# A change to a kernel

A Trainium2 kernel in raw Bass. Each change is traced through the code before it is run; then its result is given, and at the end why.

## The kernel

This version passes the check below. Parts that the changes do not touch are left out, as marked.

~~~python
from contextlib import ExitStack
import concourse.bass as bass
import numpy as np
from concourse import mybir
F32 = mybir.dt.float32
ALU = mybir.AluOpType
ACT = mybir.ActivationFunctionType
AX = mybir.AxisListType
P = 128
S = 64
XY = S * S
C = 32
L = 4
KY = 12
KX = 24
B = 32
QB = 4
NQ = B // QB
NSUB = XY // 512
BN_EPS = 1e-5
def fourier_constants():
# ... lines 22 to 26 left out
    fy = np.zeros((2, S, KY, 2, 2))
    for a in range(2):
        fy[a, :, :, a, 0] = np.cos(ay)
        fy[a, :, :, a, 1] = -np.sin(ay)
    fx = np.zeros((S, 2, 2, KX, 2))
    re = np.stack([np.cos(ax), np.sin(ax)], 1)
    im = np.stack([-np.sin(ax), np.cos(ax)], 1)
    fx[:, :, 0, :, 0] = re
    fx[:, :, 0, :, 1] = im
    fx[:, :, 1, :, 0] = -im
    fx[:, :, 1, :, 1] = re
    ix = np.zeros((2, KX, 2, 2, S, 2))
    for a in range(2):
        ix[a, :, 0, a, :, 0] = np.cos(ax).T
        ix[a, :, 1, a, :, 0] = -np.sin(ax).T
        ix[a, :, 0, a, :, 1] = np.sin(ax).T
        ix[a, :, 1, a, :, 1] = np.cos(ax).T
    wgt = np.where(ky == 0, 1.0, 2.0)[:, None] / XY
    iy = np.zeros((4, KY, 2, 4, S))
    for a in range(4):
        iy[a, :, 0, a] = wgt * np.cos(ay).T
        iy[a, :, 1, a] = -wgt * np.sin(ay).T
    f = np.float32
    return {
        "fy": fy.reshape(2 * S, KY * 4).astype(f),
        "fx": fx.reshape(2 * S, 4 * KX).astype(f),
        "ix": ix.reshape(4 * KX, 4 * S).astype(f),
        "iy": iy.reshape(8 * KY, 4 * S).astype(f),
    }
def fourier_operator(nc, barrier, ps, x, y_img, d, step0):
# ... lines 57 to 59 left out
    def sem(n):
        own.append(ctx.enter_context(nc.semaphore(n)))
        return own[-1]
    V = sb("V", [P, NQ, XY])
    XS = sb("XS", [P, KY, KX // 2, 2, B])
    W = sb("W", [P, KY, KX // 2, C])
    stage = sb("stage", [P, 4608])
    fy = sb("fy", [P, 4 * KY])
    fx = sb("fx", [P, 4 * KX])
    ix = sb("ix", [4 * KX, 4 * S])
    iy = sb("iy", [8 * KY, 4 * S])
    ident = sb("ident", [P, P])
    avg4 = sb("avg4", [P, P])
    lift = sb("lift", [P, P])
# ... lines 74 to 77 left out
    qcol = sb("qcol", [P, QB])
    qone = sb("qone", [P, QB])
    qb = sb("qb", [QB, 2])
    VB = [stage[:, 512 * k:512 * (k + 1)].rearrange("p (t n) -> p t n", n=P) for k in range(3)]
    Y1 = stage[:, 1536:1536 + 1536].rearrange("p (k n) -> p k n", n=P)
    T1 = stage[:, 3072:3072 + 1536].rearrange("p (k n) -> p k n", n=P)
    O = stage[:].rearrange("p (q k m) -> p q k m", q=NQ, k=KY)
    xs_flat = XS[:].rearrange("p k x s b -> p (k x s b)")
    T2 = [xs_flat[0:4 * KX, 768 * k:768 * (k + 1)].rearrange("p (k n) -> p k n", n=P) for k in range(2)]
    G = xs_flat[:, 3072:3072 + 1536].rearrange("p (x m) -> p x m", m=2 * KY)
    G2 = [xs_flat[0:8 * KY, 4608 + 2048 * k:4608 + 2048 * (k + 1)].rearrange("p (j n) -> p j n", n=P)
          for k in range(2)]
# ... lines 90 to 96 stand in the diff
    s_v = sem("fno_v_ready")
    s_tr = sem("fno_v_turned"); s_vb = sem("fno_vb_ready")
    s_f1 = sem("fno_f1"); s_y1 = sem("fno_y1_ready")
    s_t1p = sem("fno_y1_turned"); s_t1 = sem("fno_t1_ready")
    s_f2 = sem("fno_f2"); s_xa = sem("fno_xs_by_act"); s_xd = sem("fno_xs_by_dve")
    s_mix = sem("fno_mixed"); s_oa = sem("fno_o_by_act"); s_od = sem("fno_o_by_dve")
    s_t2p = sem("fno_o_turned"); s_t2 = sem("fno_t2_ready")
    s_gp = sem("fno_gp"); s_g = sem("fno_g_ready")
    s_g2p = sem("fno_g_turned"); s_g2 = sem("fno_g2_ready")
    s_sum = sem("fno_summed"); s_vw = sem("fno_v_written"); s_st = sem("fno_stats")
    s_bn = sem("fno_bn_dve"); s_bnp = sem("fno_bn_pe"); s_bna = sem("fno_bn_act"); s_scale = sem("fno_scale")
    s_q = sem("fno_q"); s_qv = sem("fno_q_copied"); s_qc = sem("fno_q_col")
    scale, shift = agg[:, 8:9], agg[:, 9:10]
# ... lines 110 to 128 stand in the diff
                sp.dma_start(pv[c, k, :], d[name]).then_inc(s_const, 16)
            sp.dma_start(qone[c, b:b + 1], d["q_w"]).then_inc(s_const, 16)
# ... lines 131 to 136 stand in the diff
            sp.dma_start(V[QB:QB + 3, q0:q1, :], d["grid"].unsqueeze(1).broadcast_to([3, n, XY])).then_inc(s_rows, 16)
            sp.dma_start(V[QB + 3:C, q0:q1, :], d["zero"].unsqueeze(1).broadcast_to([C - QB - 3, n, XY])).then_inc(s_rows, 16)
        v_rows(0, NQ - 1)
        sp.wait_ge(s_xr, NQ)
        v_rows(NQ - 1, NQ)
        barrier(sp, step0 + 1)
        for l in range(L - 1):
            barrier(sp, step0 + 2 + 3 * l)
            layer_weights(l + 1)
            barrier(sp, step0 + 3 + 3 * l)
            conv_weights(l + 1)
            barrier(sp, step0 + 4 + 3 * l)
        barrier(sp, step0 + 2 + 3 * (L - 1))
        barrier(sp, step0 + 3 + 3 * (L - 1))
# ... lines 151 to 157 stand in the diff
    def pe_forward(pe, n0, nq, source, first):
        def turn(t):
            q, s = divmod(t, NSUB)
            if not first:
                pe.wait_ge(s_v, NSUB * (n0 - 1) + t + 1)
            if not first or t >= 3:
                pe.wait_ge(s_vb, NSUB * n0 + t - 2)
            for j in range(4):
                piece = slice(512 * s + P * j, 512 * s + P * (j + 1))
                mm = pe.transpose(ps[:, t % 3, P * j:P * (j + 1)], source[:, q, piece], ident[:])
            mm.then_inc(s_tr, 1)
        def along_y(t):
# ... lines 170 to 173 left out
            for j in range(4):
                c = 48 * (4 * k + j)
                mm = pe.matmul(ps[:, 3 + t // 2 % 2, c:c + 48], VB[t % 3][:, j, :], fy[:], start=True, stop=True)
            mm.then_inc(s_f1, 1)
        def turn_y1(q, g):
# ... lines 179 to 183 left out
            for j in range(4):
                mm = pe.transpose(ps[:, 5 + g, P * j:P * (j + 1)], Y1[:, 4 * g + j, :], ident[:])
            mm.then_inc(s_t1p, 1)
        def along_x(q):
            pe.wait_ge(s_t1, (n0 + q + 1) * 3)
            for j in range(KY):
                mm = pe.matmul(ps[:, 5 + j // 4, 96 * (j % 4):96 * (j % 4) + 96], T1[:, j, :], fx[:], start=True, stop=True)
            mm.then_inc(s_f2, 1)
        for t in range(NSUB * (nq + 1)):
            q, s = divmod(t - NSUB, NSUB)
            if t < NSUB * nq:
                turn(t)
# ... lines 196 to 199 left out
            if t >= NSUB * nq + 2 and not first:
                keep_clock(pe, 0, 1)
            if q >= 0 and s == 7:
                along_x(q)
        if not first:
            keep_clock(pe, 0, 6)
    def y1_view(q_sub):
        return Y1.rearrange("p k (t m) -> p t k m", m=4)[:, 8 * q_sub:8 * (q_sub + 1)]
    def xs_parts():
        return [(b, h, c) for b in range(QB) for h in range(2) for c in range(2)]
    def xs_copy(op, q, b, h, c, bank=5):
        src = ps[C * b:C * (b + 1), bank:bank + 3, 0:384].rearrange("p g (k m) -> p g k m", k=4)[:, :, :, 48 * c + 24 * h:48 * c + 24 * h + 24]
        r = 64 * h + 32 * c
        dst = XS[r:r + 32].rearrange("p (g k) x s b -> p g k (x s) b", g=3)[:, :, :, :, QB * q + b]
        return op(dst, src)
    def act_copy(dst, src):
        return nc.scalar.activation(dst, src, ACT.Copy)
    def act_forward(act, n0, nq, first):
# ... lines 218 to 231 left out
        for t in range(-4, NSUB * (nq + 1) + 3):
# ... lines 233 to 237 left out
            if not first and q >= 0 and s < 3:
                xs(q, slice(3 * s, 3 * s + 3))
    def dve_forward(dve, n0, nq, first):
# ... lines 241 to 249 left out
            nc.vector.tensor_copy(T1[:, 4 * g:4 * g + 4, :].rearrange("p k n -> p (k n)"), ps[:, 5 + g, :]).then_inc(s_t1, 1)
        def xs(q, part):
            dve.wait_ge(s_f2, n0 + q + 1)
            for b, h, c in xs_parts()[8:][part]:
                xs_copy(nc.vector.tensor_copy, q, b, h, c).then_inc(s_xd, 1)
        for t in range(NSUB * (nq + 1) + 3):
            if t < NSUB * nq:
                vb(t)
            q, s = divmod(t - NSUB, NSUB)
            if 0 <= q < nq and 4 <= s <= 6:
                t1(q, s - 4)
            q, s = divmod(t - 2 * NSUB, NSUB)
# ... lines 262 to 267 stand in the diff
                pe.wait_ge(s_xa, 8 * (q - 1))
                pe.wait_ge(s_xd, 8 * (q - 1))
            for g in range(3):
                mm = pe.matmul(ps[:, 5 * (q % 2) + g, 0:384], lifts[:, P * q:P * (q + 1)],
                               FS[:, 384 * g:384 * (g + 1)], start=True, stop=True)
            mm.then_inc(s_xr, 1)
        pe.transpose(ps[:, 3, 0:P], lift[:], ident[:]).then_inc(s_lift, 1)
        pe.wait_ge(s_lay, 16)
        pe.wait_ge(s_liftc, 1)
        pe.matmul(ps[:, 4, 0:P], Y1[:, 0, :], conv[:], start=True, stop=True).then_inc(s_lift, 1)
        keep_clock(pe, 3, 8)
    def act_lift(act):
# ... lines 280 to 287 left out
        act.wait_ge(s_lift, 2)
        act_copy(conv[:], ps[:, 4, 0:P]).then_inc(s_liftc, 1)
    def dve_lift(dve):
        dve.wait_ge(s_f2, 1)
        for g in (1, 2):
            nc.vector.tensor_copy(FS[:, 384 * g:384 * (g + 1)], ps[:, 5 + g, 0:384]).then_inc(s_fs, 1)
        for q in range(NQ):
            dve.wait_ge(s_xr, q + 1)
            for b, h, c in xs_parts()[8:]:
                xs_copy(nc.vector.tensor_copy, q, b, h, c, 5 * (q % 2)).then_inc(s_xd, 1)
    def pe_mix(pe, m):
        for k in range(2, KY, 2):
# ... lines 300 to 305 stand in the diff
                pe.wait_ge(s_od if k % 2 else s_oa, m * 24 + 4 * (k // 2))
            for j in range(KX // 2):
                for h in range(2):
                    mm = pe.matmul(ps[0:C, 4 * (k % 2) + 2 * h + j // 6, 64 * (j % 6):64 * (j % 6) + 64],
                                   W[64 * h:64 * h + 64, k, j, :],
                                   XS[64 * h:64 * h + 64, k, j].rearrange("p s b -> p (s b)"), start=True, stop=True)
            mm.then_inc(s_mix, 1)
    def o_copy(op, k, b):
        src = ps[0:C, 4 * (k % 2):4 * (k % 2) + 4, 0:384].rearrange("p g (m q b) -> p g m q b", q=NQ, b=QB)[:, :, :, :, b]
        dst = O[C * b:C * (b + 1), :, k, :].rearrange("p q (g m) -> p g m q", g=4)
        return op(dst, src)
    def act_mix(act, m):
        for k in range(0, KY, 2):
            act.wait_ge(s_mix, m * KY + k + 1)
            for b in range(QB):
                o_copy(act_copy, k, b).then_inc(s_oa, 1)
    def dve_mix(dve, m):
        for k in range(1, KY, 2):
            dve.wait_ge(s_mix, m * KY + k + 1)
            for b in range(QB):
                o_copy(nc.vector.tensor_copy, k, b).then_inc(s_od, 1)
    def pe_inverse(pe, m):
        def turn_o(q):
            if q:
                pe.wait_ge(s_g2, (m * NQ + q) * 4)
            for g in range(2):
                for j in range(3):
                    k = 6 * g + 2 * j
                    mm = pe.transpose(ps[0:4 * KX, g, P * j:P * (j + 1)], O[:, q, k:k + 2, :].rearrange("p k m -> p (k m)"), ident[:])
                mm.then_inc(s_t2p, 1)
        def along_x(q):
            for g in range(3):
# ... lines 338 to 340 left out
                for j in range(2):
                    mm = pe.matmul(ps[:, 2 + g % 2, 256 * j:256 * (j + 1)], T2[q % 2][:, 2 * g + j, :], ix[:], start=True, stop=True)
                mm.then_inc(s_gp, 1)
        def turn_g(q):
            pe.wait_ge(s_g, (m * NQ + q) * 3 + 3)
            for g in range(4):
# ... lines 347 to 350 left out
                for j in range(4):
                    mm = pe.transpose(ps[0:8 * KY, g % 2, P * j:P * (j + 1)],
                                      G[:, 16 * g + 4 * j:16 * g + 4 * j + 4, :].rearrange("p x m -> p (x m)"), ident[:])
                mm.then_inc(s_g2p, 1)
        def sums(q, s):
# ... lines 356 to 362 left out
            for j in range(2):
                mm = pe.matmul(bank[:, 256 * j:256 * (j + 1)], G2[q % 2][:, 2 * s + j, :], iy[:], start=False, stop=True, skip_group_check=True)
            mm.then_inc(s_sum, 1)
        pe.wait_ge(s_lay, 16 * m + 16)
# ... lines 367 to 376 left out
        keep_clock(pe, 2, 2)
        pe.wait_ge(s_bn, 5 * m + 1)
        pe.matmul(ps[:, 0, 0:1], avg4[:], agg[:, 0:1], start=True, stop=True).then_inc(s_bnp, 1)
        pe.wait_ge(s_bn, 5 * m + 3)
        pe.matmul(ps[:, 1, 0:1], avg4[:], agg[:, 3:4], start=True, stop=True).then_inc(s_bnp, 1)
        keep_clock(pe, 2, 3)
    def dve_inverse(dve, m):
# ... lines 384 to 408 left out
        mean, var, dev, sq = agg[:, 0:1], agg[:, 1:2], agg[:, 2:3], agg[:, 3:4]
# ... lines 410 to 413 left out
        nc.vector.scalar_tensor_tensor(sq, dev, dev, var, ALU.mult, ALU.add).then_inc(s_bn, 1)
# ... lines 415 to 426 left out
    s_scl = sem("fno_scl")
    def act_inverse(act, m):
        def g(q):
            for g in range(3):
# ... lines 431 to 434 left out
                dst = G.rearrange("p x (k r) -> p k x r", r=2)[:, 4 * g:4 * g + 4]
                nc.scalar.activation(dst, src, ACT.Copy).then_inc(s_g, 1)
# ... lines 437 to 439 left out
            act.activation(V[:, q, 512 * s:512 * (s + 1)], ps[:, 4 + t % 4, :], ACT.Identity, bias=wb_col[:]).then_inc(s_vw, 1)
        act.wait_ge(s_const, 16 * NDMA)
        nc.scalar.copy(wb_col[:], pv[:, 0, bass.ds(m, 1)]).then_inc(s_wb, 1)
        g(0)
        act.wait_ge(s_wb, m + 1)
        for q in range(NQ):
            for s in range(NSUB):
                vw(q, s)
                if q + 1 < NQ and s == 2:
                    g(q + 1)
        act.wait_ge(s_bn, 5 * m + 4)
        nc.scalar.activation(agg[:, 5:6], agg[:, 4:5], ACT.Sqrt).then_inc(s_bna, 1)
# ... lines 452 to 459 stand in the diff
        with pe.Fori(0, L - 1) as l:
            pe_mix(pe, l)
            barrier(pe, step0 + 2 + 3 * l)
            pe_inverse(pe, l)
            barrier(pe, step0 + 3 + 3 * l)
            pe_forward(pe, NQ * l + 1, NQ, V, False)
            barrier(pe, step0 + 4 + 3 * l)
        pe_mix(pe, L - 1)
        barrier(pe, step0 + 2 + 3 * (L - 1))
        pe_inverse(pe, L - 1)
        barrier(pe, step0 + 3 + 3 * (L - 1))
        pe.wait_ge(s_qc, 2)
        pe.matmul(ps[0:QB, 4, 0:1], qone[:], agg[:, 9:10], start=True, stop=True).then_inc(s_q, 1)
        for t in range(NQ * NSUB):
# ... lines 474 to 476 left out
            pe.matmul(ps[0:QB, t % 4, :], qcol[:], V[:, q, 512 * s:512 * (s + 1)], start=True, stop=True).then_inc(s_q, 1)
    def scalar_program(act):
# ... lines 479 to 486 left out
            act.wait_ge(s_scale, l + 1)
            act_forward(act, NQ * l + 1, NQ, False)
            barrier(act, step0 + 4 + 3 * l)
        act_mix(act, L - 1)
        barrier(act, step0 + 2 + 3 * (L - 1))
        act_inverse(act, L - 1)
        barrier(act, step0 + 3 + 3 * (L - 1))
        act.wait_ge(s_q, 1)
        act.activation(qb[:, 1:2], ps[0:QB, 4, 0:1], ACT.Identity, bias=qb[:, 0:1]).then_inc(s_qc, 1)
        act.wait_ge(s_qc, 3)
        for t in range(NQ * NSUB):
            q, s = divmod(t, NSUB)
# ... lines 499 to 507 stand in the diff
        with dve.Fori(0, L - 1) as l:
            dve_mix(dve, l)
            barrier(dve, step0 + 2 + 3 * l)
            dve_inverse(dve, l)
            barrier(dve, step0 + 3 + 3 * l)
            dve_forward(dve, NQ * l + 1, NQ, False)
            barrier(dve, step0 + 4 + 3 * l)
        dve_mix(dve, L - 1)
        barrier(dve, step0 + 2 + 3 * (L - 1))
        dve_inverse(dve, L - 1)
        barrier(dve, step0 + 3 + 3 * (L - 1))
# ... lines 519 to 524 stand in the diff
            for rows in (slice(C, 2 * C), slice(2 * C, P)):
                nc.gpsimd.memset(V[rows, part].rearrange("p q n -> p (q n)"), 0.0).then_inc(s_vzero, 1)
    return ctx, dict(sync=sync_program, tensor=tensor_program, scalar=scalar_program, vector=vector_program,
                     gpsimd=gpsimd_program), step0 + 3 * L, own
# ... lines 529 to 534 stand in the diff
WEIGHTS = 8192
class Names:
    pass
def signals(nc, ctx, tag, names):
    return [ctx.enter_context(nc.semaphore(f"{tag}_{n}")) for n in names]
def wait_apart(eng, m, *waits):
    waits = [(sem, eng.snap(value)) for sem, value in waits]
    eng.wait_ge(m.weights, 16)
    for sem, value in waits:
        eng.wait_ge(sem, value)
def pair(t, n, w=ROW):
    return t[:, bass.ds(n * w, w)]
def bcast(ap, w):
    return ap.unsqueeze(2).broadcast_to(list(ap.shape) + [w])
def rolled(m, s, nth, nprep, steps, before=lambda: None, values=None):
    def program(eng):
# ... lines 551 to 557 stand in the diff
                for v in values(it):
                    eng.wait_ge(m.weights, v)
            for step in steps:
                for k in range(2):
                    step(eng, 2 * it + k, k)
    return program
def layer_norm(nc, m, j, eps=LN_EPS, src=None):
    s = m.ln
    src = m.H if src is None else src
    h3, xc3, sq3 = (t[:].rearrange("p (n d) -> p n d", d=D) for t in (src, m.XC, m.SQ))
    def vector(dve):
        nc.vector.tensor_reduce(m.msum[:], h3, AX.X, ALU.add).then_inc(s.dve, 1)
        dve.wait_ge(s.dve, 5 * j + 1)
        nc.vector.tensor_scalar(m.mean[:], m.msum[:], 1.0 / D, None, ALU.mult).then_inc(s.dve, 1)
        dve.wait_ge(s.dve, 5 * j + 2)
        nc.vector.tensor_tensor(xc3, h3, bcast(m.mean[:], D), ALU.subtract).then_inc(s.dve, 1)
        dve.wait_ge(s.square, j + 1)
        nc.vector.tensor_reduce(m.ssq[:], sq3, AX.X, ALU.add).then_inc(s.dve, 1)
        dve.wait_ge(s.dve, 5 * j + 4)
        nc.vector.tensor_scalar(m.var[:], m.ssq[:], 1.0 / D, eps, ALU.mult, ALU.add).then_inc(s.dve, 1)
    def scalar(act):
        act.wait_ge(s.dve, 5 * j + 3)
        nc.scalar.activation(m.SQ[:], m.XC[:], ACT.Square).then_inc(s.square, 1)
# ... lines 581 to 587 stand in the diff
    sb = lambda n, s: work.enter_context(nc.sbuf_tensor("att_" + n, s, F32))
    s = Names()
    (s.prep, s.xn, s.turned, s.xt, s.proj, s.qk, s.v, s.scores, s.centred, s.probs, s.turnedp, s.pt,
     s.heads, s.ready, s.turnedo, s.ot, s.out, s.free, s.zero) = signals(nc, ctx, "att", (
        "prep", "xn", "turned", "xt", "proj", "qk", "v", "scores", "centred", "probs", "turnedp", "pt",
        "heads", "ready", "turnedo", "ot", "out", "free", "zero"))
    ps, ident, H = m.ps, m.ident, m.H
    wqk = wb("wqk", [P, 2 * D])
    wv = wb("wv", [P, D + 2])
    wo = wb("wo", [P, D])
    L2 = range(2)
    xn = [sb(f"xn{k}", [P, NC, D + 1]) for k in L2]
# ... lines 600 to 612 left out
    def sync(sp):
        sp.wait_ge(s.zero, 3)
        for dst, src in ((wqk, d["att_wqk"]), (wv, d["att_wv"]), (wo, d["att_wo"])):
            m.n_weights += 1
            sp.dma_start(dst[0:D + 1], src).then_inc(m.weights, 16)
    def zero():
        for w in (wqk, wv, wo):
            nc.vector.memset(w[D:P], 0.0).then_inc(s.zero, 1)
    def prep():
        for k in L2:
            nc.vector.memset(xt[k][D:P], 0.0).then_inc(s.prep, 1)
            nc.vector.memset(ot[k][D:P], 0.0).then_inc(s.prep, 1)
            nc.vector.memset(pr[k][:], 0.0).then_inc(s.prep, 1)
            nc.vector.memset(v[k][:, :, D:D + 1], 1.0).then_inc(s.prep, 1)
            nc.vector.memset(xn[k][:, :, D:D + 1], 1.0).then_inc(s.prep, 1)
            nc.vector.memset(o[k][:, :, D:D + 1], 1.0).then_inc(s.prep, 1)
# ... lines 629 to 634 stand in the diff
        pe.wait_ge(s.xn, n + 1)
        for c in range(NC):
            mm = pe.transpose(bank(k, 0)[0:D + 1, P * c:P * (c + 1)], xn[k][:, c, :], ident[:])
        mm.then_inc(s.turned, 1)
    def copy_xt(act, n, k):
        act.wait_ge(s.turned, n + 1)
        nc.scalar.activation(xt[k][0:D + 1].rearrange("p c n -> p (c n)"), bank(k, 0)[0:D + 1, 0:NC * P], ACT.Copy).then_inc(s.xt, 1)
    def project(pe, n, k):
        pe.wait_ge(s.xt, n + 1)
        x = xt[k][:].rearrange("p c n -> p (c n)")
        for j in range(2):
            pe.matmul(bank(k, 1 + j)[0:D, 0:NC * P], wqk[:, D * j:D * (j + 1)], x, start=True, stop=True)
# ... lines 647 to 653 left out
        src = bank(k, 3)[:, 0:(D + 2) * NC].rearrange("p (c e) -> p c e", c=NC)
# ... lines 655 to 666 left out
        src = ps[:, 4 * k:4 * k + 2, :].rearrange("p g (c t) -> p (g c) t", t=256)[:, 0:NC, 0:T]
# ... lines 668 to 671 left out
    def exponent(act, n, k):
        act.wait_ge(s.centred, 2 * n + 2)
        for b in range(2):
            h = slice(D * b, D * (b + 1))
# ... lines 676 to 678 left out
    def turn_probs(pe, n, k):
        pe.wait_ge(s.probs, n + 1)
        for c in range(NC):
            for e in range(NC):
                mm = pe.transpose(bank(k, c)[:, P * e:P * (e + 1)], pr[k][:, c, e, :], ident[:])
# ... lines 684 to 696 left out
        src = bank(k, 3)[:, 0:(D + 1) * NC].rearrange("p (c e) -> p c e", c=NC)
# ... lines 698 to 704 left out
    def turn_out(pe, n, k):
        pe.wait_ge(s.ready, 3 * n + 3)
        for c in range(NC):
            mm = pe.transpose(bank(k, 0)[0:D + 1, P * c:P * (c + 1)], o[k][:, c, :], ident[:])
# ... lines 709 to 720 left out
    return dict(sync=sync, zero=zero,
                tensor=rolled(m, s, nth, NPREP, [turn_x, project, scores, turn_probs, heads, turn_out, project_out]),
                scalar=rolled(m, s, nth, NPREP, [copy_xt, copy_qk, exponent, copy_ot]),
                vector=rolled(m, s, nth, NPREP, [normalise, copy_v, centre, copy_pt, divide, add_out], prep))
def common(nc, ctx):
    sb = lambda n, s: ctx.enter_context(nc.sbuf_tensor(n, s, F32))
    m = Names()
    m.H, m.XC, m.SQ = sb("H", [P, NP * ROW]), sb("XC", [P, NP * ROW]), sb("SQ", [P, NP * ROW])
    N = NP * NC
    m.msum, m.mean, m.ssq, m.var, m.rstd, m.mhalf = (sb(n, [P, N]) for n in ("msum", "mean", "ssq", "var", "rstd", "mhalf"))
# ... lines 731 to 740 left out
    m.ln = Names()
    (m.ln.dve, m.ln.square, m.ln.rstd, m.ln.mhalf, m.ln.twice) = signals(nc, ctx, "ln", (
        "dve", "square", "rstd", "mhalf", "twice"))
    return m
def slices(nc, ctx, work, m, d, nth):
# ... lines 746 to 754 left out
    ps, ident, H = m.ps, m.ident, m.H
    HD, G, HP = 8, 64, 4
# ... lines 757 to 788 left out
    def sync(sp):
        sp.wait_ge(s.zero, 1)
        for dst, src in ((wx, "wx"), (ws, "ws"), (wfx[0:D + 1], "wfx"), (wq, "wqT"), (wk, "wkT"), (wv, "wvT"), (wout, "wout")):
            m.n_weights += 1
            sp.dma_start(dst[:], d["ffn_" + src]).then_inc(m.weights, 16)
# ... lines 794 to 811 left out
    def weights_vector():
# ... lines 813 to 832 left out
        dve.wait_ge(s.wsl, 1)
        dve.wait_ge(s.wslz, 1)
        dve.tensor_copy(wsl[0:D + 1], ps[0:D + 1, 0, :]).then_inc(s.wslc, 1)
        dve.wait_ge(s.wslc, 3)
        dve.tensor_tensor(wsl[D:D + 1], wsl[D:D + 1], rows[D:D + 1, 0:HD * G], ALU.add).then_inc(s.wslc, 1)
        dve.wait_ge(s.wslc, 4)
        dve.tensor_tensor(wsl[0:D + 1], wsl[0:D + 1], t, ALU.mult).then_inc(s.wslc, 2)
        dve.wait_ge(s.wab, 1)
        for b in range(2):
            r = slice(D * b, D * (b + 1))
            dve.tensor_copy(wqk[r, r], ps[r, 1, 0:D]).then_inc(s.wabc, 1)
        dve.tensor_copy(wvo[:], ps[:, 2, 0:HP * D]).then_inc(s.wabc, 1)
# ... lines 845 to 850 stand in the diff
        pe.wait_ge(s.xn, n + 1)
        for c in range(NC):
            mm = pe.transpose(bank(k, 0)[0:D + 1, P * c:P * (c + 1)], xn[k][:, c, :], ident[:])
        mm.then_inc(s.turned, 1)
    def copy_xt(act, n, k):
        act.wait_ge(s.turned, n + 1)
        nc.scalar.activation(xt[k][0:D + 1].rearrange("p c n -> p (c n)"), bank(k, 0)[0:D + 1, 0:NC * P], ACT.Copy).then_inc(s.xt, 1)
    def copy_xb(act, n, k):
        act.wait_ge(s.xn, n + 1)
        for b in range(2):
            r = slice(D * b, D * (b + 1))
            a = nc.scalar.activation(xb[k][r, :, b, 0:D], xn[k][r, :, 0:D], ACT.Copy)
# ... lines 863 to 868 left out
    def centre(dve, n, k):
        src = ps[:, 4 * k + 1:4 * k + 4, :].rearrange("p c (h g) -> p (c h) g", g=G)
        dst = w[k][:].rearrange("p c (h g) -> p (c h) g", g=G)
# ... lines 872 to 874 left out
        nc.vector.tensor_tensor(dst, src, bcast(top[k][:], G), ALU.subtract).then_inc(s.centred, 1)
# ... lines 876 to 895 left out
    def turn_weights(pe, n, k):
        for c in range(NC):
            if c == 2:
                pe.wait_ge(s.wt, 2 * n + 1)
            for hp in range(HP):
                mm = pe.transpose(bank(k, 2 + c % 2)[:, P * hp:P * (hp + 1)], w[k][:, c, P * hp:P * (hp + 1)], ident[:])
# ... lines 902 to 919 left out
    def turn_z(pe, n, k):
        pe.wait_ge(s.zn, 4 * n + 4)
        for b in range(2):
            for hp in range(HP):
                mm = pe.transpose(bank(k, b)[0:D + 1, P * hp:P * (hp + 1)], zn[k][:, b, hp, :], ident[:])
# ... lines 925 to 940 left out
    def slice_qv(pe, n, k):
        pe.wait_ge(s.stc, n + 1)
        pe.matmul(bank(k, 2), wqk[:], st[k][:].rearrange("p h b g -> p (h b g)"), start=True, stop=True)
        for j in range(2):
            r = slice(D * j, D * (j + 1))
# ... lines 946 to 954 left out
    def slice_scores(pe, n, k):
        wait_apart(pe, m, (s.qvc, n + 1))
        for j in range(2):
            r = slice(D * j, D * (j + 1))
# ... lines 959 to 964 left out
        src = bank(k, 1).rearrange("p (m g) -> p m g", g=G)
# ... lines 966 to 969 left out
    def exponent_slices(act, n, k):
        act.wait_ge(s.sd, 2 * n + 2)
        for j in range(2):
            r = slice(D * j, D * (j + 1))
# ... lines 974 to 976 left out
    def turn_probs(pe, n, k):
        pe.wait_ge(s.probs, n + 1)
        for hp in range(HP):
            for b in range(2):
                q = 2 * hp + b
                mm = pe.transpose(bank(k, 2 + q // 4)[:, P * (q % 4):P * (q % 4 + 1)], pr[k][:, hp, b, :], ident[:])
# ... lines 983 to 993 left out
    def divide(dve, n, k):
        src = ps[:, 4 * k:4 * k + 2, 0:(D + 1) * 4].rearrange("p a (m e) -> p a m e", m=4)
# ... lines 996 to 999 left out
        dst = ow[k][:].rearrange("p (a h) b e -> p a (h b) e", a=2)
        for a in range(2):
            nc.vector.tensor_tensor(dst[:, a], src[:, a, :, 0:D], bcast(rv[:, a, :], D), ALU.mult).then_inc(s.own, 1)
# ... lines 1003 to 1018 left out
    r = lambda steps, before=lambda: None: rolled(m, s, nth, NPREP, steps, before)
# ... lines 1020 to 1026 left out
class Link:
    def __init__(self, eng, sem, base):
        self.eng, self.sem, self.base, self.n = eng, sem, base, 0
    def __call__(self, instruction):
        self.n += 1
        instruction.then_inc(self.sem, 1)
        self.eng.wait_ge(self.sem, self.base + self.n)
def experts(nc, ctx, work, m, d, nth):
# ... lines 1035 to 1041 left out
    ps, ident, H = m.ps, m.ident, m.H
    E, HID = 8, 128
    N = NP * NC
# ... lines 1045 to 1053 left out
    XTA = sb("XTA", [P, NP * NC * P])
# ... lines 1055 to 1071 left out
    def sync(sp):
        sp.wait_ge(s.zero, 2)
        for dst, src in ((gb, "moe_gb"), (wr, "moe_wr"), (w1[0:D + 1], "moe_w1"), (w2, "moe_w2")):
            m.n_weights += 1
            sp.dma_start(dst[:], d[src]).then_inc(m.weights, 16)
# ... lines 1077 to 1079 left out
        m.n_weights += 1
        sp.dma_start(iota[:], d["iota8"].broadcast_to([P, E])).then_inc(m.weights, 16)
    def zero():
        nc.vector.memset(b2[:], 0.0).then_inc(s.zero, 1)
        nc.vector.memset(w1[D:P], 0.0).then_inc(s.zero, 1)
    def prep():
        for k in L2:
            nc.vector.memset(xn[k][:, :, D:D + 1], 1.0).then_inc(s.prep, 1)
            nc.vector.memset(xt[k][D:D + 1], 1.0).then_inc(s.prep, 1)
            nc.vector.memset(wp[k][:], 0.0).then_inc(s.prep, 1)
        nc.vector.memset(m.junk[:], 0.0).then_inc(s.free, 2)
        nc.vector.memset(m.junk2[:], 0.0).then_inc(s.free2, 2)
# ... lines 1092 to 1097 stand in the diff
        pe.wait_ge(s.xn, n + 1)
        for c in range(NC):
            mm = pe.transpose(ps[0:D + 1, k, P * c:P * (c + 1)], xn[k][:, c, :], ident[:])
        mm.then_inc(s.turned, 1)
    def copy_xt(act, n, k):
        act.wait_ge(s.turned, n + 1)
        act.wait_ge(s.free, n + 1)
# ... lines 1105 to 1111 stand in the diff
        pool.wait_ge(s.xt, n + 1)
        nc.gpsimd.tensor_copy(pair(XTA[0:D + 1], n, NC * P), xt[k][:].rearrange("p c n -> p (c n)")).then_inc(s.xta, 1)
    def router(pe, n, k):
        pe.wait_ge(s.xt, n + 1)
        for c in range(NC):
            mm = pe.matmul(ps[:, 2 + k, E * c:E * (c + 1)], xt[k][:, c, :], wr[:], start=True, stop=True)
        mm.then_inc(s.router, 1)
    def pick(dve, n, k):
        dve.wait_ge(s.router, n + 1)
        nc.vector.tensor_copy(lg[k][:].rearrange("p c e -> p (c e)"), ps[:, 2 + k, 0:NC * E]).then_inc(s.best, 1)
        for c in range(NC):
            nc.vector.max(best[k][:, c, :], ps[:, 2 + k, E * c:E * (c + 1)]).then_inc(s.best, 1)
# ... lines 1124 to 1134 left out
    def gates(dve):
        dve.wait_ge(s.free, NP + 2)
# ... lines 1137 to 1154 left out
    def turn_gates(pe, n, k):
        wait_apart(pe, m, (s.wp, n + 1))
        pe.transpose(gate_bank[0:32 * NC, 0:P], wp[k][:].rearrange("p c e -> p (c e)"), ident[:]).then_inc(s.turnedw, 1)
# ... lines 1158 to 1191 left out
    r = lambda steps, before=lambda: None: rolled(m, s, nth, NPREP, steps, before)
    def tensor(pe):
        r([turn_x, router])(pe)
        pe.wait_ge(s.xta, NP)
        pe.wait_ge(s.gates, 9)
        with pe.Fori(0, NP // 2) as it:
# ... lines 1198 to 1207 left out
    def scalar(act):
        r([copy_xt])(act)
        exps(act)
        with act.Fori(0, NP) as n:
            for e in range(E):
                activate(act, n, e)
    def vector(dve):
# ... lines 1215 to 1219 left out
        add_biases(dve, 0, 0)
        with dve.Fori(0, NP // 2 - 1) as it:
            for k in L2:
                n = 2 * it + k
                copy_gates(dve, n + 1, 1 - k)
                add_biases(dve, n + 1, 1 - k)
                combine(dve, n, k)
                stage_gates(dve, n + 2, k)
        copy_gates(dve, NP - 1, 1)
        add_biases(dve, NP - 1, 1)
        for k in L2:
            combine(dve, NP - 2 + k, k)
# ... lines 1232 to 1238 stand in the diff
    return dict(vector=vector)
def recurrence(nc, ctx, work, m, d, nth):
    wb = m.weight
    sb = lambda n, s: work.enter_context(nc.sbuf_tensor("rw_" + n, s, F32))
    s = Names()
    (s.prep, s.xn, s.turned, s.xf, s.mixed, s.proj, s.projc, s.projd, s.second, s.cum, s.decays, s.sq,
     s.norms, s.rkk, s.keys, s.mats, s.masked, s.tokmaj, s.out, s.on, s.sq2, s.gr, s.turnedo, s.ot, s.y,
     s.free, s.gated) = signals(nc, ctx, "rw", (
        "prep", "xn", "turned", "xf", "mixed", "proj", "projc", "projd", "second", "cum", "decays", "sq",
        "norms", "rkk", "keys", "mats", "masked", "tokmaj", "out", "on", "sq2", "gr", "turnedo", "ot", "y",
        "free", "gated"))
    wtok, inv_pe, inv_dve, chunk_pe, chunk_dve = ([ctx.enter_context(nc.semaphore(f"rw_{n}{k}")) for k in range(2)]
                                                  for n in ("wtok", "inv_pe", "inv_dve", "chunk_pe", "chunk_dve"))
    ps, ident, H = m.ps, m.ident, m.H
# ... lines 1253 to 1287 left out
    be = [sb(f"be{k}", [P, CH, D]) for k in L2]
# ... lines 1289 to 1299 left out
    S = [sb(f"S{k}", [P, D]) for k in L2]
# ... lines 1301 to 1307 left out
    half = lambda b: slice(D * b, D * (b + 1))
    NPREP = 8
    def sync(sp):
# ... lines 1311 to 1315 left out
        for dst, n in ((wv, "W_v"), (ag, "A_g")):
            for b in range(2):
                m.n_weights += 1
                sp.dma_start(dst[half(b)], d["rw_" + n]).then_inc(m.weights, 16)
        for dst, n in ((bg, "B_g"), (wo, "W_o"), (tri, "tri"), (maskT, "maskT"), (levT, "levT"), (lev0, "lev0"), (ones, "ones"), (eye, "eye2")):
            m.n_weights += 1
            sp.dma_start(dst[:], d["rw_" + n]).then_inc(m.weights, 16)
# ... lines 1323 to 1326 left out
        for i, t in enumerate(block.values()):
            ins = nc.vector.memset(t[:], 0.0)
        ins.then_inc(s.prep, 1)
    def prep():
        for k in L2:
            nc.vector.memset(xn[k][:, :, D:D + 1], 1.0)
            nc.vector.memset(o[k][:, :, D:D + 1], 1.0)
            nc.vector.memset(xf[k][:, 0:1], 0.0)
        nc.vector.memset(mh[:], -0.5).then_inc(s.prep, 5)
        nc.vector.memset(m.junk[:], 0.0).then_inc(s.free, 2)
        nc.vector.wait_ge(m.weights, 16 * m.n_weights)
        nc.vector.tensor_scalar(cols[:, 10:11], cols[:, 7:8], -1.0, 1.0, ALU.mult, ALU.add).then_inc(s.prep, 1)
# ... lines 1339 to 1344 stand in the diff
        if k == 0:
            pe.wait_ge(s.xn, n + 1)
            pe.transpose(bank(k, 3)[:, 0:P], ident[:], ident[:])
        wait_apart(pe, m, (s.xn, n + 1))
        for b in range(2):
            for c in range(CH):
                mm = pe.matmul(bank(k, 0)[half(b), D * c:D * (c + 1)], xn[k][half(b), c, 0:D], eye[half(b)], start=True, stop=True)
        mm.then_inc(s.turned, 1)
    def copy_xf(dve, n, k):
        dve.wait_ge(s.turned, n + 1)
        nc.vector.tensor_copy(xf[k][:, 1:], bank(k, 0)[:, 0:T]).then_inc(s.xf, 1)
    def mix(dve, n, k):
# ... lines 1357 to 1399 left out
    def sigmoids(act, n, k):
        act.wait_ge(s.second, n + 1)
        nc.scalar.activation(a[k][:].rearrange("p c d -> p (c d)"), bank(k, 0)[:, 0:T], ACT.Tanh, bias=cols[:, 11:12], scale=0.5).then_inc(s.sq, 1)
        act.wait_ge(wtok[k], 4 * m.turn + 1)
        nc.scalar.activation(wt[k][:], wt[k][:], ACT.Tanh, scale=0.5).then_inc(s.sq, 1)
    def root(act, n, k):
        act.wait_ge(wtok[k], 4 * m.turn + 2)
# ... lines 1407 to 1412 left out
    def cumulate(pe, n, k):
        pe.wait_ge(wtok[k], 4 * m.turn + 3)
# ... lines 1415 to 1419 left out
        src = bank(k, 3)[:, 0:CH * P]
        nc.scalar.activation(ce[k][:].rearrange("p c j t -> p (c j t)"), src, ACT.Exp)
        nc.scalar.activation(ci[k][:], src.rearrange("p (c e) -> p c e", c=CH)[:, :, 0:D], ACT.Exp, scale=-1.0).then_inc(s.decays, 1)
    def keys(dve, n, k):
# ... lines 1424 to 1426 left out
        dve.wait_ge(wtok[k], 4 * m.turn + 4)
# ... lines 1428 to 1477 left out
    def level_a(pe, n, k, j):
        if j == 0:
            wait_apart(pe, m, (s.masked, 3 * n + 3))
        else:
            wait_apart(pe, m, (inv_dve[k], 10 * m.turn + 2 * j))
# ... lines 1483 to 1487 left out
    def level_a_copy(dve, n, k, j):
        dve.wait_ge(inv_pe[k], 10 * m.turn + 2 * j + 1)
        nc.vector.tensor_copy(U[k][:], third(bank(k, 2)[:, 0:T])).then_inc(inv_dve[k], 1)
    def level_b(pe, n, k, j):
        wait_apart(pe, m, (inv_dve[k], 10 * m.turn + 2 * j + 1))
# ... lines 1493 to 1499 left out
    def level_b_sub(dve, n, k, j):
        dve.wait_ge(inv_pe[k], 10 * m.turn + 2 * j + 2)
# ... lines 1502 to 1504 left out
    def right_side(pe, n, k, c):
        if c == 0:
            wait_apart(pe, m, (inv_dve[k], 10 * m.turn + 10), (s.rkk, n + 1))
# ... lines 1508 to 1516 left out
    def at(c, i):
        return 3 * CH * m.turn + 3 * c + i + 1
# ... lines 1519 to 1521 left out
    def solve(pe, n, k, c):
# ... lines 1523 to 1527 left out
        q = slice(D * c, D * (c + 1))
# ... lines 1529 to 1590 left out
    def group_root(pool, n, k):
        pool.wait_ge(s.on, 8 * n + 4)
        nc.gpsimd.tensor_tensor(gn[k][:, 4, :], gn[k][:, 3, :], mh[:], ALU.pow).then_inc(s.gr, 1)
    def turn_out(pe, n, k):
        pe.wait_ge(s.gated, 2 * n + 2)
        for c in range(CH):
            mm = pe.transpose(bank(k, 2)[0:D + 1, P * c:P * (c + 1)], o[k][:, c, :], ident[:])
# ... lines 1598 to 1608 left out
        nc.vector.tensor_tensor(pair(H, n), pair(H, n), bank(k, 3)[:, 0:T], ALU.add).then_inc(s.free, 1)
    def with_index(f, j):
        return lambda eng, n, k: f(eng, n, k, j)
    inv = lambda fa, fb: [with_index(f, j) for j in range(5) for f in (fa, fb)]
    chunks = lambda *fs: [with_index(f, c) for c in range(CH) for f in fs]
    r = lambda steps, before=lambda: None, values=None: rolled(m, s, nth, NPREP, steps, before, values)
    def pe_values(it):
        return [2 * it + 1, 2 * it + 2, 5 * (2 * it) + 5, 5 * (2 * it + 1) + 5, 3 * (2 * it) + 3, 3 * (2 * it + 1) + 3] \
            + [10 * it + i for i in range(1, 11)] + [9 * it + i for i in range(1, 10)]
    return dict(sync=sync, zero=zero,
                tensor=r([turn_x, project, second, cumulate, matrices] + inv(level_a, level_b) + chunks(right_side, solve, advance)
                         + [bonus, turn_out, project_out], values=pe_values),
# ... lines 1621 to 1627 stand in the diff
        operator_done = ctx.enter_context(nc.semaphore("operator_done"))
        s_tokens = ctx.enter_context(nc.semaphore("tokens_loaded"))
        s_out = ctx.enter_context(nc.semaphore("out_written"))
        ps = ctx.enter_context(nc.psum_tensor("ps", [P, 8, 512], F32))
        y_img = nc.dram_tensor("image_tokens", [B, XY], F32, kind="Internal").ap()
        def operator_barrier(eng, k):
            eng.drain().then_inc(operator_done, 1)
            eng.wait_ge(operator_done, 4 * k)
        def barrier(eng, k):
            eng.drain().then_inc(stage_done, 1)
            eng.wait_ge(stage_done, 5 * (k - step))
        fno_ctx, fno, step, fno_signals = fourier_operator(nc, operator_barrier, ps, x, y_img, d, 0)
# ... lines 1640 to 1642 left out
        m.ident = ctx.enter_context(nc.sbuf_tensor("tok_ident", [P, P], F32))
# ... lines 1644 to 1647 left out
        for make, nth in ((attention, 1), (slices, 2), (recurrence, 3), (experts, 5)):
            work = ExitStack()
            blocks.append(make(nc, ctx, work, m, d, nth))
            work.close()
        att, sli, rec, moe = blocks
        halves = [slice(D * b, D * (b + 1)) for b in range(2)]
        h4 = m.H[:].rearrange("p (q c d) -> p q c d", q=NP, c=NC)
        def load(sp):
            sp.dma_start(m.ident[:], d["ident"]).then_inc(s_tokens, 16)
# ... lines 1657 to 1664 left out
        def store(sp):
            dst = out.rearrange("(q b) (c t) d -> b c t q d", b=2, c=NC)
            for b, r in enumerate(halves):
                for c in range(NC):
                    sp.dma_start(dst[b, c], h4[r, :, c, :]).then_inc(s_out, 16)
            sp.wait_ge(s_out, 16 * 2 * NC)
        def program(name):
            def run(eng):
                def do(part):
                    if name in part and name != "sync":
                        part[name](eng)
                if name in fno:
                    fno[name](eng)
                barrier(eng, step + 1)
                if name == "sync":
                    for sem in fno_signals:
                        eng.sem_clear(sem)
                barrier(eng, step + 2)
                if name == "sync":
                    load(eng)
# ... lines 1685 to 1689 left out
                if name == "gpsimd":
                    nc.gpsimd.memset(m.mhalf[:], -0.5).then_inc(m.ln.mhalf, 1)
                barrier(eng, step + 3)
                for n, block in enumerate((att, sli, rec)):
                    do(norm[n])
                    do(block)
                    barrier(eng, step + 4 + n)
                do(norm[3])
                do(twice)
                barrier(eng, step + 7)
                do(norm[4])
                do(moe)
                barrier(eng, step + 8)
                if name == "sync":
                    store(eng)
# ... lines 1705 to 1711 left out
def token_arrays(i):
# ... lines 1713 to 1715 left out
    a["ident"]=np.eye(128,dtype=np.float32)
# ... lines 1717 to 1755 left out
def operator_arrays(i):
    g = lambda n: np.asarray(i["L0_tok_" + n])
    a = fourier_constants()
    a["avg4"] = np.kron(np.ones((QB, QB)), np.eye(C)).astype(np.float32) / np.float32(QB)
    line = np.linspace(0.0, 1.0, S, dtype=np.float32)
    a["grid"] = np.stack([np.repeat(line, S), np.tile(line, S), np.ones(XY, np.float32)])
    a["zero"] = np.zeros((C - QB - 3, XY), np.float32)
    a["q_w"] = g("q_w")
    for n, images in (("lift", QB), ("lifts", B)):
        a[n] = np.zeros((P, images * C), np.float32)
        for b in range(images):
            c = slice(C * b, C * (b + 1))
# ... lines 1768 to 1771 left out
    for b in range(QB):
# ... lines 1773 to 1777 left out
    a["q_b4"] = np.tile(g("q_b").reshape(1, 1), (QB, 1))
    return a
def kernel(**inputs):
# ... lines 1781 to 1784 left out
    laid = {**operator_arrays(inputs), **token_arrays(inputs),
            "x": np.asarray(inputs["x"]).reshape(B, XY), "txt": np.asarray(inputs["txt"])}
# ... lines 1787 to 1790 left out
    out = nc.dram_tensor("out_0", (B, T, D), F32, kind="ExternalOutput").ap()
# ... lines 1792 to 1794 left out
~~~

## The check

Each version is built for the chip and then run in the instruction-level simulator with its race detector on. The run must end, and the outputs must be finite and agree with the reference within bounds. A version can fail by a data race, a semaphore race, a deadlock, NaN or inf, wrong values, a read of memory that it has not written, or a refusal by the build. The simulator fills memory that was never written with NaN and refuses most reads of bytes that still belong to an earlier tile. The race detector takes semaphore waits and drains, with what follows from them, as order. Queue order serves between TensorE's matmuls and transposes, except in the row-tile case below; on another engine it does not order a compute instruction's write after an earlier compute instruction's read, whatever the distance. It also counts as data races, when nothing orders them, two engines on one PSUM bank and 32-partition quadrant, reads included; two matmuls from different row tiles of one tiling mode into one bank and quadrant; and two Pool instructions in which different Q7 cores both read or both write the same 16 partitions, the cores being counted from each operand's start partition. A wait on an engine's compute instruction covers its earlier compute instructions. Most reads of SBUF or PSUM bytes last written under another tensor's name are refused, padding included.

## Change 1, to the kernel above

~~~diff
--- before.py
+++ after.py
@@ -90,7 +90,7 @@
     V0 = xs_flat[:, 0:XY].rearrange("p (q n) -> p q n", q=1)
     FS = V[:, NQ - 1, 0:1152]
     lifts = V[:, NQ - 1, 1152:1152 + NQ * P]
-    s_const = sem("fno_const"); s_zero = sem("fno_zero"); s_lay = sem("fno_layer_weights")
+    s_const = sem("fno_const"); s_zero = sem("fno_v0_zero"); s_qzero = sem("fno_qone_zero"); s_lay = sem("fno_layer_weights")
     s_w = sem("fno_mode_weights"); s_x = sem("fno_images"); s_rows = sem("fno_v_rows"); s_yout = sem("fno_out")
     s_xr = sem("fno_lifted"); s_fs = sem("fno_fs_ready")
     s_lift = sem("fno_lift_products"); s_liftc = sem("fno_lift_products_copied"); s_vzero = sem("fno_v_zero")
@@ -110,19 +110,18 @@
     def sync_program(sp):
         n = 0
         sp.dma_start(V0[0:B, 0, :], x).then_inc(s_x, 16)
-        sp.dma_start(ident[:], d["ident"]).then_inc(s_x, 16)
-        sp.wait_ge(s_zero, 1)
+        for dst, src in ((ident, d["ident"]), (fy, d["fy"]), (fx, d["fx"])):
+            sp.dma_start(dst[:], src).then_inc(s_x, 16)
+        sp.wait_ge(s_zero, 2)
         sp.dma_start(V0[B:B + 3, 0, :], d["grid"]).then_inc(s_x, 16)
-        for dst, src in ((fy, d["fy"]), (fx, d["fx"]), (ix, d["ix"]), (iy, d["iy"]), (lifts, d["lifts"]),
-                         (lift, d["lift"]), (avg4, d["avg4"])):
+        for dst, src in ((lifts, d["lifts"]), (lift, d["lift"]), (ix, d["ix"]), (iy, d["iy"]), (avg4, d["avg4"])):
             sp.dma_start(dst[:] if dst is not lifts else dst, src).then_inc(s_const, 16); n += 1
         def layer_weights(l):
             sp.dma_start(W[:].rearrange("p k x c -> p (k x c)"), d["modes"][bass.ds(l, 1)].rearrange("l p n -> (l p) n")).then_inc(s_w, 16)
         def conv_weights(l):
             sp.dma_start(conv[:], d["w_blocks"][bass.ds(l, 1)].rearrange("l c e -> (l c) e")).then_inc(s_lay, 16)
         conv_weights(0)
-        layer_weights(0)
-        sp.wait_ge(s_zero, 2)
+        sp.wait_ge(s_qzero, 1)
         for b in range(QB):
             c = slice(C * b, C * (b + 1))
             for k, name in enumerate(("w_b", "bn_g", "bn_b")):
@@ -131,6 +130,7 @@
             n += 4
         sp.dma_start(qb[0:QB, 0:1], d["q_b4"]).then_inc(s_const, 16); n += 1
         assert n == NDMA, n
+        layer_weights(0)
         def v_rows(q0, q1):
             n = q1 - q0
             sp.dma_start(V[0:QB, q0:q1, :], x[QB * q0:QB * q1, :].rearrange("(q b) n -> b q n", b=QB)).then_inc(s_rows, 16)
@@ -151,7 +151,7 @@
         sp.wait_ge(s_qv, NQ * NSUB)
         sp.dma_start(y_img.rearrange("(q b) n -> b q n", b=QB), V[0:QB]).then_inc(s_yout, 16)
         sp.wait_ge(s_yout, 16)
-    NDMA = 7 + 4 * QB + 1
+    NDMA = 5 + 4 * QB + 1
     def keep_clock(pe, bank, n):
         for _ in range(n):
             pe.matmul(ps[:, bank, :], ident[:], stage[:, 0:512], start=True, stop=True)
@@ -262,6 +262,7 @@
             if not first and q >= 0 and s < 3:
                 xs(q, slice(3 * s, 3 * s + 3))
     def pe_lift(pe):
+        pe.wait_ge(s_const, 16 * NDMA)
         pe.wait_ge(s_fs, 3)
         for q in range(NQ):
             if q >= 2:
@@ -300,6 +301,7 @@
             pe.wait_ge(s_const, m * 24 + 4 * (k // 2))
         pe.wait_ge(s_w, 16 * m + 16)
         pe.transpose(ps[:, 0, 0:P], ident[:], ident[:])
+        keep_clock(pe, 0, 1)
         for k in range(KY):
             if k >= 2:
                 pe.wait_ge(s_w, 16)
@@ -452,8 +454,7 @@
     wb_col = sb("wb_col", [P, 1])
     s_wb = sem("fno_wb")
     def tensor_program(pe):
-        pe.wait_ge(s_x, 48)
-        pe.wait_ge(s_const, 16 * NDMA)
+        pe.wait_ge(s_x, 5 * 16)
         pe_forward(pe, 0, 1, V0, True)
         pe_lift(pe)
         barrier(pe, step0 + 1)
@@ -499,9 +500,8 @@
             act.wait_ge(s_q, t + 2)
             act.activation(V[0:QB, q, 512 * s:512 * (s + 1)], ps[0:QB, t % 4, :], ACT.Identity, bias=qb[:, 1:2]).then_inc(s_qv, 1)
     def vector_program(dve):
-        nc.vector.memset(V0[B:2 * B, 0, :], 0.0)
         nc.vector.memset(V0[2 * B:P, 0, :], 0.0).then_inc(s_zero, 1)
-        nc.vector.memset(qone[:], 0.0).then_inc(s_zero, 1)
+        nc.vector.memset(qone[:], 0.0).then_inc(s_qzero, 1)
         dve_forward(dve, 0, 1, True)
         dve_lift(dve)
         barrier(dve, step0 + 1)
@@ -519,6 +519,8 @@
         dve.wait_ge(s_const, 16 * NDMA)
         nc.vector.tensor_scalar(qcol[:], qone[:], scale, None, ALU.mult).then_inc(s_qc, 2)
     def gpsimd_program(pool):
+        nc.gpsimd.memset(V0[B:2 * B, 0, :], 0.0).then_inc(s_zero, 1)
+        pool.wait_ge(s_zero, 2)
         for part in (slice(0, NQ - 1), slice(NQ - 1, NQ)):
             if part.start:
                 pool.wait_ge(s_xr, NQ)
@@ -529,6 +531,7 @@
 D = 64
 T = 192
 NP = 16
+TURNS = NP // 2
 NC = 3
 ROW = NC * D
 LN_EPS = 1e-5
@@ -551,7 +554,6 @@
         before()
         eng.wait_ge(m.weights, 16 * m.n_weights)
         eng.wait_ge(s.prep, nprep)
-        eng.wait_ge(m.ln.rstd, nth)
         with eng.Fori(0, NP // 2) as it:
             m.turn = it
             if values:
@@ -581,7 +583,11 @@
     def gpsimd(pool):
         pool.wait_ge(s.dve, 5 * j + 5)
         pool.wait_ge(s.mhalf, 1)
-        nc.gpsimd.tensor_tensor(m.rstd[:], m.var[:], m.mhalf[:], ALU.pow).then_inc(s.rstd, 1)
+        for t in range(TURNS):
+            if TURNS * j + t:
+                pool.wait_ge(s.rstd, TURNS * j + t)
+            c = slice(2 * NC * t, 2 * NC * (t + 1))
+            nc.gpsimd.tensor_tensor(m.rstd[:, c], m.var[:, c], m.mhalf[:, c], ALU.pow).then_inc(s.rstd, 1)
     return dict(vector=vector, scalar=scalar, gpsimd=gpsimd)
 def attention(nc, ctx, work, m, d, nth):
     wb = m.weight
@@ -629,6 +635,7 @@
         nc.vector.memset(m.junk[:], 0.0).then_inc(s.free, 2)
     def normalise(dve, n, k):
         dve.wait_ge(s.free, n + 1)
+        dve.wait_ge(m.ln.rstd, TURNS * (nth - 1) + 1 + m.turn)
         nc.vector.tensor_tensor(xn[k][:, :, 0:D], pair(m.XC, n).rearrange("p (c d) -> p c d", d=D),
                                 bcast(pair(m.rstd, n, NC), D), ALU.mult).then_inc(s.xn, 1)
     def turn_x(pe, n, k):
@@ -845,6 +852,7 @@
         dve.memset(m.junk[:], 0.0).then_inc(s.prep, 5)
     def normalise(dve, n, k):
         dve.wait_ge(s.free, n + 1)
+        dve.wait_ge(m.ln.rstd, TURNS * (nth - 1) + 1 + m.turn)
         nc.vector.tensor_tensor(xn[k][:, :, 0:D], pair(m.XC, n).rearrange("p (c d) -> p c d", d=D),
                                 bcast(pair(m.rstd, n, NC), D), ALU.mult).then_inc(s.xn, 1)
     def turn_x(pe, n, k):
@@ -1092,6 +1100,7 @@
         nc.vector.memset(m.junk3[:], 0.0).then_inc(s.outs, 2)
     def normalise(dve, n, k):
         dve.wait_ge(s.free, n + 1)
+        dve.wait_ge(m.ln.rstd, TURNS * (nth - 1) + 1 + m.turn)
         nc.vector.tensor_tensor(xn[k][:, :, 0:D], pair(m.XC, n).rearrange("p (c d) -> p c d", d=D),
                                 bcast(pair(m.rstd, n, NC), D), ALU.mult).then_inc(s.xn, 1)
     def turn_x(pe, n, k):
@@ -1105,7 +1114,7 @@
         nc.scalar.activation(xt[k][0:D].rearrange("p c n -> p (c n)"), ps[0:D, k, 0:NC * P], ACT.Identity,
                              bias=gb[:, 1:2], scale=gb[:, 0:1]).then_inc(s.xt, 1)
     def zero_xt():
-        nc.gpsimd.wait_ge(m.ln.rstd, nth)
+        nc.gpsimd.wait_ge(m.ln.rstd, TURNS * nth)
         nc.gpsimd.memset(XTA[D:P], 0.0).then_inc(s.xtz, 1)
     def keep_xt(pool, n, k):
         pool.wait_ge(s.xtz, 1)
@@ -1232,7 +1241,7 @@
     return dict(sync=sync, tensor=tensor, scalar=scalar, vector=vector, gpsimd=r([keep_xt], zero_xt), zero=zero)
 def second_norm(nc, m, s):
     def vector(dve):
-        dve.wait_ge(m.ln.rstd, s)
+        dve.wait_ge(m.ln.rstd, TURNS * s)
         nc.vector.tensor_tensor(m.SQ[:].rearrange("p (n d) -> p n d", d=D), m.XC[:].rearrange("p (n d) -> p n d", d=D),
                                 bcast(m.rstd[:], D), ALU.mult).then_inc(m.ln.twice, 1)
         dve.wait_ge(m.ln.twice, 1)
@@ -1339,6 +1348,7 @@
         nc.vector.tensor_scalar(cols[:, 11:12], cols[:, 9:10], 0.5, None, ALU.mult).then_inc(s.prep, 1)
     def normalise(dve, n, k):
         dve.wait_ge(s.free, n + 1)
+        dve.wait_ge(m.ln.rstd, TURNS * (nth - 1) + 1 + m.turn)
         nc.vector.tensor_tensor(xn[k][:, :, 0:D], pair(m.XC, n).rearrange("p (c d) -> p c d", d=D),
                                 bcast(pair(m.rstd, n, NC), D), ALU.mult).then_inc(s.xn, 1)
     def turn_x(pe, n, k):
@@ -1621,7 +1631,7 @@
                 scalar=r([copy_proj_act, sigmoids, root, decays, copy_tokmaj, square, copy_ot]),
                 vector=r([normalise, copy_xf, mix, copy_proj_dve, rates, finish_rates, keys, mask] + inv(level_a_copy, level_b_sub)
                          + chunks(copy_right, copy_u, keep_state) + [group_norm, add_out], prep),
-                gpsimd=r([group_root]))
+                gpsimd=r([group_root], lambda: nc.gpsimd.wait_ge(m.ln.rstd, TURNS * nth)))
 def early_fusion(nc, x, txt, d, out):
     with ExitStack() as ctx:
         stage_done = ctx.enter_context(nc.semaphore("stage_done"))
~~~

### Trace

1. The diff, in order.
 - Semaphores: `s_zero` renamed `fno_v0_zero`; new `s_qzero`.
 - Sync: `fy` and `fx` join `ident` on `s_x`, ahead of `sp.wait_ge(s_zero, 2)`. The `s_const` list becomes five DMAs. The qone wait is now on `s_qzero`. `layer_weights(0)` moves after the `assert`.
 - `NDMA` becomes `5 + 4 * QB + 1`.
 - `pe_lift`: new wait on `s_const`.
 - `pe_mix`: new `keep_clock(pe, 0, 1)` on PSUM bank 0, reading `stage[:, 0:512]`.
 - `tensor_program`: waits `s_x` 80 only.
 - Vector and Pool: the memset of `V0[B:2 * B]` moves to Pool, which then waits `s_zero` 2.
 - `TURNS = 8`; `rolled` loses its `rstd` wait.
 - `layer_norm` on Pool: eight slices of `m.rstd`, one increment each.
 - Four `normalise` functions gain a wait; `zero_xt`, `second_norm` and recurrence's Pool program wait on scaled counts.

2. Constant counts. `s_const`: lifts, lift, ix, iy, avg4 give n = 5; four trips of `n += 4` give 21; `q_b4` gives 22. NDMA = 5 + 16 + 1 = 22, so the assert holds and the full count is 352. `s_x`: x, ident, fy, fx, grid give 80, the value that `pe.wait_ge(s_x, 5 * 16)` asks. Both are totals, so no subset of DMAs can meet them. The odd waits in `pe_mix` on `s_const` reach at most 3·24 + 20 = 92, below 352, and PE already waited 352 in `pe_lift`.

3. V0 initialisation. Partitions 0-31 come from the x DMA, 32-63 from Pool, 64-127 from Vector; the three are disjoint. The grid DMA overwrites 32-34, so does it follow Pool's memset? `s_zero` has exactly two increments, one per engine, and sync waits for 2. Could Vector's two memsets alone meet it, as in the old scheme? No: qone's now increments `s_qzero`. PE reads V0 after `s_x` 80, which includes the grid DMA, itself behind both memsets; the chain covers all 128 partitions. Closed.

4. Who else touches those bytes? V0 lies in XS, whose copies follow `s_f2`, later than PE's reads and therefore later than Pool's memset. Pool's next memsets write V, a different tensor. The three Pool destinations start at partitions 32, 32 and 64, and `pool.wait_ge(s_zero, 2)` follows the new memset's completion. The Trainium skill's GPSIMD page warns that consecutive Pool instructions are no barrier between cores; here the wait supplies one. Pool is allowed to write SBUF. No wait cycle: Vector issues its memset first.

5. qone and layer weights. qone's DMAs write after `sp.wait_ge(s_qzero, 1)`, behind the memset. pv needs no memset visible here. `layer_weights(0)` writes W, read first in `pe_mix` after `pe.wait_ge(s_w, 16 * m + 16)` = 16 at m = 0. Sync reaches that DMA without needing anything from PE, since `sp.wait_ge(s_xr, NQ)` comes later. Closed.

6. PE's delayed `s_const` wait. What does the first `pe_forward` read? `source` = V0, `ident` and `fy` and `fx`, all under `s_x`; `keep_clock` there is guarded by `if not first`. VB, Y1, T1 come from other engines by their own waits. `lifts` and `lift` are read in `pe_lift`, after the 352 wait; `conv` is behind `s_lay` 16. ix, iy, avg4 come later still. Other engines that might read pv after the operator's first barrier inherit PE's wait through it; ACT and Vector print their own 352 waits too. Closed.

7. `keep_clock(pe, 0, 1)` in `pe_mix`. It writes all of bank 0, 512 fp32 columns, exactly 2 KiB, and reads `ident` and `stage[:, 0:512]`, which is VB[0].
 - Was stage written? VB[0] is refilled at t = 0, 3, 6 in the first forward, before barrier step0+1; at later m before barrier `step0 + 4 + 3 * l` of the preceding trip. So no NaN read and no open writer.
 - Could O, which overlays stage, be written while it is read? ACT's first `o_copy` waits `s_mix` ≥ 12m + 1, incremented by a later PE matmul, and a wait on an engine's compute instruction covers its earlier compute instructions. Vector's starts at 12m + 2. Ordered.
 - Could another engine still read bank 0? Its readers in forward are drained by the same barrier.
 - Row tiles: mix matmuls use 64-row tiles, for even k h = 0 into banks 0 and 1 and h = 1 into banks 2 and 3. The added matmul uses all 128 rows, so it is not a second row tile of the same tiling mode. The two tiles of that mode go to different banks: 0-1 and 2-3 for even k, 4-5 and 6-7 for odd.
 - `has_written`: the following matmuls carry `start=True`, so the bits left by the added matmul do not matter; bank 0 columns 384:512 are not read by `o_copy`.

8. The sliced power. NP·NC = 48 columns; t = 0 writes 0:6, t = 3 writes 18:24, t = 7 writes 42:48, complete. At j = 0, t = 0 there is no self wait; at t = 7 it waits 7; at j = 1, t = 0 it waits 8; j = 4 ends at 40. Each increment is ordered after the last by that self wait. `var` is read after `s.dve` 5j + 5.

9. `normalise`. For turn `it`, k = 0 and 1 read columns 6·it to 6·it + 6, exactly slice t = it. Its wait is 8(nth−1) + 1 + it. nth = 1: 1, 4 at it = 3, 8 at the last. nth = 2: 9 to 16. nth = 3: 17 to 24. nth = 5: 33 to 40, produced by j = 4. Each is met only once the needed slice is written. Is `m.turn` the loop's value? `m.turn = it` is set inside the `Fori` of each engine's own program before the steps, and the four functions have `nth` as a parameter of the enclosing function. A register wait of this kind already exists with `4 * m.turn + 1`. How many registers that leaves on Vector cannot be counted from the printed lines.

10. Waits lost with the removed line in `rolled`. PE's `turn_x` waits `s.xn`; ACT's `copy_xt` waits `s.turned`, `copy_xb` waits `s.xn`; all descend from `normalise`. Recurrence's Pool program regains 24 and the experts' `zero_xt` waits 40, so Pool's own powers finish before the block's Pool work. Slices' remaining program lines are left out. Vector reads of `m.XC` follow its `s.square` wait, and rstd ≥ 8j + 1 also follows `s.dve` 5j + 5.

11. Reuse of `m.rstd`. Pool's next norm overwrites it while `normalise` might be reading? The all-engine `barrier(eng, step + 4 + n)` sits between. For `twice`, `TURNS * s` scales the old count by eight; its call site is left out, but s counted norms before and each norm now gives eight. Norm 4's Pool write comes after barrier step+7. Closed.

12. Weighing. No counted semaphore is short and no moved read precedes its writer. The riskiest new access is `keep_clock` reading stage and writing bank 0 in `pe_mix`, closed by the preceding barrier and by `act.wait_ge(s_mix, m * KY + k + 1)`. Residual doubt lies in omitted lines and register use. The forecast is a pass.

Verdict before the run: it passes the check (chance of passing: 84 in 100).

### Result

The version passed the check.

## Why change 1 passed

A near version failed with a semaphore race:

~~~text
SemaphoreRace: SP (I-57) waits for semaphore $105 fno_zero >= 2, which can be met by Pool (I-9431) (incremented it to 1), DVE (I-6801) (incremented it to 2) and also by DVE (I-6801) (incremented it to 2), DVE (I-6802) (incremented it to 3): on hardware the wait may pass after either.
~~~

From that version to this one:

~~~diff
--- before.py
+++ after.py
@@ -91,5 +91,5 @@
     FS = V[:, NQ - 1, 0:1152]
     lifts = V[:, NQ - 1, 1152:1152 + NQ * P]
-    s_const = sem("fno_const"); s_zero = sem("fno_zero"); s_lay = sem("fno_layer_weights")
+    s_const = sem("fno_const"); s_zero = sem("fno_v0_zero"); s_qzero = sem("fno_qone_zero"); s_lay = sem("fno_layer_weights")
     s_w = sem("fno_mode_weights"); s_x = sem("fno_images"); s_rows = sem("fno_v_rows"); s_yout = sem("fno_out")
     s_xr = sem("fno_lifted"); s_fs = sem("fno_fs_ready")
@@ -122,5 +122,5 @@
             sp.dma_start(conv[:], d["w_blocks"][bass.ds(l, 1)].rearrange("l c e -> (l c) e")).then_inc(s_lay, 16)
         conv_weights(0)
-        sp.wait_ge(s_zero, 3)
+        sp.wait_ge(s_qzero, 1)
         for b in range(QB):
             c = slice(C * b, C * (b + 1))
@@ -302,4 +302,5 @@
         pe.wait_ge(s_w, 16 * m + 16)
         pe.transpose(ps[:, 0, 0:P], ident[:], ident[:])
+        keep_clock(pe, 0, 1)
         for k in range(KY):
             if k >= 2:
@@ -501,5 +502,5 @@
     def vector_program(dve):
         nc.vector.memset(V0[2 * B:P, 0, :], 0.0).then_inc(s_zero, 1)
-        nc.vector.memset(qone[:], 0.0).then_inc(s_zero, 1)
+        nc.vector.memset(qone[:], 0.0).then_inc(s_qzero, 1)
         dve_forward(dve, 0, 1, True)
         dve_lift(dve)
~~~

The weakest place is the zeroing of `V0`, now split between Pool (`V0[B:2 * B]`) and Vector (`V0[2 * B:P]`). Sync's `sp.wait_ge(s_zero, 2)` must mean that both are done, because the next DMA writes the grid into partitions 32 to 34, inside Pool's 32 to 63. In this version `s_zero` gets exactly two increments, one from each engine, and the memset of `qone` counts on `s_qzero`, which its own `sp.wait_ge(s_qzero, 1)` reads.

The near version kept `nc.vector.memset(qone[:], 0.0).then_inc(s_zero, 1)`, so `s_zero` could reach 3. The message names both ways for SP (I-57) to pass at 2: Pool (I-9431) with DVE (I-6801), or DVE (I-6801) with DVE (I-6802) and nothing from Pool. On the second way the grid DMA could land first and Pool's late memset erase its rows; that consequence was not run.

The rule comes from the message: a counted wait, unless an earlier wait of its engine has already shown the count, must not be reachable by different sets of increments; one that is ordered after the wait, or after the increments that the wait counts, makes no second set. Before the change both increments came from Vector, so 2 could be reached only by both. The other moved waits hold by totals: `s_x` 80 from five DMAs, `s_const` 352 from 22. Pool's `s.rstd` increments are each made after a wait on the preceding one.

On a chip. No chip run of this version is shown, and a pass in the simulator leaves that open.

The trace in hindsight. The forecast was right. Step 3 decided it: it asked whether Vector's two memsets alone could meet the wait, and closed that with the memset of `qone` moved to `s_qzero`, the difference from the near version that the message concerns; the other, `keep_clock(pe, 0, 1)` in `pe_mix`, touches no semaphore. The recounts agree: 22 constant DMAs, `s_x` 80, `s_const` waits of at most 92 in `pe_mix`, `rstd` ranges 1 to 8 up to 33 to 40. Step 9 left the register count open, and the accepted build settles that. Step 11 took `TURNS * s` without the call site of `second_norm`, and step 10 left the rest of the slices' program unseen; the simulator pass supports both, for the checker only.

To carry over. When one of several memsets behind a counted semaphore moves to another engine, list every increment on that semaphore and check that no other subset can reach the awaited value first; an unrelated increment from one of the engines is enough to break it if it is ordered neither after the wait nor after the increments that the wait counts.
